# A change to a kernel

A Trainium2 kernel in raw Bass. Each change is traced through the code before it is run; then its result is given, and at the end why.

## The inputs

From the reference program:

~~~python
kernel_name = 'mk_cond_resid_d2_seqx_r4_6b83bc'
~~~

The reference program's inputs, by name, type and shape:

~~~text
x: float32 [16, 256, 256]
cond_8: float32 [16, 8]
L0_cond_W_up: float32 [8, 512, 256]
L0_cond_b_up: float32 [8, 512]
L0_cond_W_gate: float32 [8, 512, 256]
L0_cond_b_gate: float32 [8, 512]
L0_cond_W_down: float32 [8, 256, 512]
L0_cond_b_down: float32 [8, 256]
L1_cond_skill_gate: float32 [8, 256, 1024]
L1_cond_skill_up: float32 [8, 256, 1024]
L1_cond_skill_down: float32 [8, 1024, 256]
L1_cond_shared_gate: float32 [256, 1024]
L1_cond_shared_up: float32 [256, 1024]
L1_cond_shared_down: float32 [1024, 256]
~~~

## The kernel

This version passes the check below.

~~~python
from contextlib import ExitStack
import concourse.bass as bass
from concourse import mybir
P = 128
ALU = mybir.AluOpType
ACT = mybir.ActivationFunctionType
F32 = mybir.dt.float32
F32R = mybir.dt.float32r
I32 = mybir.dt.int32
U32 = mybir.dt.uint32
NUM_MOE_LAYERS = 12
MIX = 1.0 / NUM_MOE_LAYERS
PLAN = [("S", 0), ("S", 1), ("A", 0), ("A", 1), ("S", 2), ("A", 2), ("A", 3),
        ("L", 0), ("L", 1), ("B", 0), ("B", 1), ("S", 3), ("B", 2), ("B", 3)]
LAST_PLAN = [step for step in PLAN if step[0] != "L"]
NPOS = len(PLAN)
LAG = 2
GATE, UP, DOWN = range(3)
PIECES = 12
SPLIT_AT = {0: [2], 1: [3], 2: [4], 3: [5], 5: [6], 6: [7], 7: [8], 8: [9], 9: [10], 10: [11], 11: [12]}
LAST_SPLIT_AT = {0: [2], 1: [3], 2: [4], 3: [5], 4: [6], 5: [7], 6: [8], 7: [9], 8: [10], 9: [11]}
AHEAD = 1
SHARED_PIECES = 6
BLK = 32
X_BATCH, UP_BATCH, GATE_BATCH, DOWN_BATCH = 0, 1, 3, 5
BATCHES = 7
BATCH_AT = {0: 0, 1: 1, 2: 2, 3: 3, 4: 4, 6: 5, 7: 6}
def kernel_body(
    nc: bass.Bass,
    x: bass.AP,
    cond: bass.AP,
    up0_w: bass.AP,
    up0_b: bass.AP,
    gate0_w: bass.AP,
    gate0_b: bass.AP,
    down0_w: bass.AP,
    down0_b: bass.AP,
    skill_gate: bass.AP,
    skill_up: bass.AP,
    skill_down: bass.AP,
    shared_gate: bass.AP,
    shared_up: bass.AP,
    shared_down: bass.AP,
    out: bass.AP,
):
    B, S, D = x.shape
    E, H = up0_b.shape
    I = shared_gate.shape[1]
    SC, DC, HC = S // P, D // P, H // P
    HALF = I // 2
    IC = HALF // P
    assert (SC, DC, HC, IC) == (2, 2, 4, 4) and cond.shape == (B, E) and E == 8
    Q = P // BLK
    DQ, HQ = D // Q, H // Q
    def position(b, j):
        return 2 + NPOS * b + j
    def piece(b, m):
        return PIECES * b + m
    def batch(s, i):
        return BATCHES * s + i
    ctx = ExitStack()
    with ctx:
        def sb(name, shape, dt=F32):
            return ctx.enter_context(nc.sbuf_tensor(name, shape, dt))
        def bank(name, shape):
            return ctx.enter_context(nc.psum_tensor(name, shape, F32))
        def sem(name):
            return ctx.enter_context(nc.semaphore(name))
        ident = sb("ident", [P, P])
        ones = sb("ones", [B, P])
        logits = sb("logits", [B, E])
        top = sb("top", [B, 8])
        top_at = sb("top_at", [B, 8], U32)
        neg_max = sb("neg_max", [B, 1])
        exps = sb("exps", [B, 8])
        exp_sum = sb("exp_sum", [B, 1])
        exp_inv = sb("exp_inv", [B, 1])
        probs = sb("probs", [B, 2])
        pair_sum = sb("pair_sum", [B, 1])
        pair_inv = sb("pair_inv", [B, 1])
        pair_w = sb("pair_w", [B, 2])
        pair_w2 = sb("pair_w2", [B, 2])
        choice = sb("choice", [B, 2])
        choice_diag = sb("choice_diag", [B, B, 2])
        weight = sb("weight", [B, 2])
        weight_diag = sb("weight_diag", [B, B, 2])
        route = sb("route", [P, B, 2])
        expert = sb("expert", [P, B, 2], I32)
        bias_rows = sb("bias_rows", [E * HC, 2, P])
        bias_down_rows = sb("bias_down_rows", [E, D])
        bias_up = sb("bias_up", [P, E * HC])
        bias_gate = sb("bias_gate", [P, E * HC])
        bias_down = sb("bias_down", [P, E * DC])
        x_raw = sb("x_raw", [P, S // BLK, DQ])
        up0_raw = sb("up0_raw", [P, H // BLK, DQ])
        gate0_raw = sb("gate0_raw", [P, H // BLK, DQ])
        down0_raw = sb("down0_raw", [P, D // BLK, HQ])
        turned = [sb(f"turned{r}", [P, H]) for r in range(2)]
        xT = sb("xT", [P, DC, S])
        xT_hi, xT_lo = sb("xT_hi", [P, DC, S], F32R), sb("xT_lo", [P, DC, S], F32R)
        up0_hi, up0_lo = sb("up0_hi", [P, DC, H], F32R), sb("up0_lo", [P, DC, H], F32R)
        gate0_hi, gate0_lo = sb("gate0_hi", [P, DC, H], F32R), sb("gate0_lo", [P, DC, H], F32R)
        down0_hi, down0_lo = sb("down0_hi", [P, HC, D], F32R), sb("down0_lo", [P, HC, D], F32R)
        x1T = sb("x1T", [P, DC, S])
        x1_hi, x1_lo = sb("x1_hi", [P, DC, S], F32R), sb("x1_lo", [P, DC, S], F32R)
        raw = [[sb(f"raw{r}_{k}", [P, DC * HALF]) for k in ("gate", "up", "down")] for r in range(2)]
        w_hi = [[sb(f"w_hi{r}_{k}", [P, DC * HALF], F32R) for k in ("gate", "up", "down")] for r in range(4)]
        w_lo = [[sb(f"w_lo{r}_{k}", [P, DC * HALF], F32R) for k in ("gate", "up", "down")] for r in range(4)]
        act_out = sb("act_out", [P, 2, 2, S])
        hidden = sb("hidden", [P, 2, 2, S])
        h_hi = [sb(f"h_hi{r}", [P, 2, S], F32R) for r in range(2)]
        h_lo = [sb(f"h_lo{r}", [P, 2, S], F32R) for r in range(2)]
        y = sb("y", [P, SC, D])
        gate_ps = [bank(f"gate_ps{r}", [P, 2, S]) for r in range(2)]
        up_ps = [bank(f"up_ps{r}", [P, 2, S]) for r in range(2)]
        sum0_ps = [bank(f"sum0_ps{r}", [P, 512]) for r in range(2)]
        out_ps = [bank(f"out_ps{r}", [P, 512]) for r in range(2)]
        s_ident0 = sem("ident_zeroed")
        s_ident = sem("ident_ready")
        s_cond = sem("cond_loaded")
        s_bias = sem("bias_loaded")
        s_chain = sem("vector_chain")
        s_top = sem("top_ready")
        s_exp = sem("exps_ready")
        s_top_at = sem("top_at_ready")
        s_diag = sem("choice_diag_ready")
        s_spread = sem("choices_spread")
        s_wdiag = sem("weight_diag_ready")
        s_wspread = sem("weights_spread")
        s_expert = sem("experts_ready")
        s_biasT = sem("bias_transposed")
        s_x = sem("x_loaded")
        s_w0 = [sem(f"layer0_{k}_loaded") for k in ("gate", "up", "down")]
        s_raw = [[sem(f"raw{r}_{k}_loaded") for k in ("gate", "up", "down")] for r in range(2)]
        s_tr = sem("batch_transposed")
        s_tr_hi = sem("batch_hi_ready")
        s_tr_lo = sem("batch_lo_ready")
        s_shared_hi = sem("shared_piece_hi_ready")
        s_shared_lo = sem("shared_piece_lo_ready")
        s_w_hi = sem("piece_hi_ready")
        s_w_lo = sem("piece_lo_ready")
        s_up0 = sem("first_layer0_up_done")
        s_gu = sem("gate_up_done")
        s_act = sem("act_done")
        s_mul = sem("hidden_done")
        s_h_hi = sem("hidden_hi_ready")
        s_h_lo = sem("hidden_lo_ready")
        s_down = sem("down_done")
        s_act_c0 = sem("last_act_chunk0_done")
        s_mul_c0 = sem("last_hidden_chunk0_done")
        s_h_hi_c0 = sem("last_hidden_chunk0_hi_ready")
        s_h_lo_c0 = sem("last_hidden_chunk0_lo_ready")
        s_x1T = sem("x1T_ready")
        s_x1_hi = sem("x1_hi_ready")
        s_x1_lo = sem("x1_lo_ready")
        s_free = [sem(f"out_bank{r}_read") for r in range(2)]
        s_out = sem("out_stored")
        def half_of(kind, k):
            return k // 2 + (2 if kind == "S" else 0)
        def chunk(r, kind, dc, ic):
            c = dc * HALF + ic * P
            return w_hi[r][kind][:, c:c + P], w_lo[r][kind][:, c:c + P]
        def raw_order(t, kind):
            return t[:, :].rearrange("p (k a c) -> p k c a", c=DC, a=P) if kind == DOWN else t[:, :]
        def split_view(t, kind):
            return t[:, :].rearrange("p (k c a) -> p k c a", c=DC, a=P) if kind == DOWN else t[:, :]
        def sum_cols(sc):
            return out_ps[sc][:, 0:D].rearrange("p (c a) -> p c a", c=DC)
        def y_cols(sc):
            return y[:, sc, :].rearrange("p (a c) -> p c a", c=DC)
        def batch_views(i):
            flat = "p a b -> p (a b)"
            if i == X_BATCH:
                return tuple(t[:, :, :].rearrange(flat) for t in (xT, xT_hi, xT_lo))
            t = turned[i % 2]
            if i < GATE_BATCH:
                return t[:, :], up0_hi[:, i - UP_BATCH, :], up0_lo[:, i - UP_BATCH, :]
            if i < DOWN_BATCH:
                return t[:, :], gate0_hi[:, i - GATE_BATCH, :], gate0_lo[:, i - GATE_BATCH, :]
            k = 2 * (i - DOWN_BATCH)
            return (t[:, :].rearrange("p (k a c) -> p k c a", c=DC, a=P),
                    down0_hi[:, k:k + 2, :].rearrange("p k (c a) -> p k c a", c=DC),
                    down0_lo[:, k:k + 2, :].rearrange("p k (c a) -> p k c a", c=DC))
        def loop(eng, count):
            return nc.Fori(0, count, engines=(eng.engine,), hint_back_edge=True)
        block = ctx.enter_context(nc.Block())
        @block.sync
        def _(sp):
            out_rows = out.rearrange("b (c p) d -> b p c d", c=SC)
            x_blocks = x.rearrange("b (n r) (q k) -> b q r n k", r=BLK, q=Q)
            layer0_blocks = [gate0_w.rearrange("e (n r) (q k) -> e q r n k", r=BLK, q=Q),
                             up0_w.rearrange("e (n r) (q k) -> e q r n k", r=BLK, q=Q),
                             down0_w.rearrange("e (n r) (q k) -> e q r n k", r=BLK, q=Q)]
            layer0_raw = [gate0_raw, up0_raw, down0_raw]
            skill_rows = [skill_gate.rearrange("e (p c) i -> e p c i", p=P),
                          skill_up.rearrange("e (p c) i -> e p c i", p=P),
                          skill_down.rearrange("e (c p) d -> e p c d", p=P)]
            shared_rows = [shared_gate.rearrange("(p c) i -> p c i", p=P),
                           shared_up.rearrange("(p c) i -> p c i", p=P),
                           shared_down.rearrange("(c p) d -> p c d", p=P)]
            def raw_view(r, kind):
                return raw[r][kind][:, :].rearrange("p (c n) -> p c n", c=(IC if kind == DOWN else DC))
            def load_blocks(raw, blocks, at, loaded):
                for q in range(Q):
                    sp.dma_start(raw[q * BLK:(q + 1) * BLK, :, :],
                                 blocks[bass.ds(at, 1), q].rearrange("o r n k -> (o r) n k")).then_inc(loaded, 16)
            def load_x(s):
                load_blocks(x_raw, x_blocks, s, s_x)
            def load_layer0(kind, e):
                load_blocks(layer0_raw[kind], layer0_blocks[kind], e, s_w0[kind])
            def load_piece(m, e):
                h, kind = m // 3, m % 3
                k = h % 2
                rows = skill_rows[kind][bass.ds(e, 1)].rearrange("o p c n -> (o p) c n")
                part = rows[:, k * IC:(k + 1) * IC, :] if kind == DOWN else rows[:, :, k * HALF:(k + 1) * HALF]
                sp.dma_start(raw_view(h % 2, kind), part).then_inc(s_raw[h % 2][kind], 16)
            def pick(s, choice_no):
                return sp.value_load(expert[0:1, bass.ds(s, 1), choice_no:choice_no + 1].rearrange("p a b -> p (a b)"),
                                     min_val=0, max_val=E - 1)
            sp.dma_start(logits[:, :], cond[:, :]).then_inc(s_cond, 16)
            load_x(0)
            sp.dma_start(raw_view(0, GATE), shared_rows[GATE][:, :, 0:HALF]).then_inc(s_raw[0][GATE], 16)
            sp.wait_ge(s_top_at, 1)
            e_a = sp.value_load(top_at[0:1, 0:1], min_val=0, max_val=E - 1)
            for kind in (UP, GATE, DOWN):
                load_layer0(kind, e_a)
            sp.dma_start(raw_view(0, UP), shared_rows[UP][:, :, 0:HALF]).then_inc(s_raw[0][UP], 16)
            sp.dma_start(raw_view(0, DOWN), shared_rows[DOWN][:, 0:IC, :]).then_inc(s_raw[0][DOWN], 16)
            for kind in (GATE, UP):
                sp.dma_start(raw_view(1, kind), shared_rows[kind][:, :, HALF:I]).then_inc(s_raw[1][kind], 16)
            sp.dma_start(raw_view(1, DOWN), shared_rows[DOWN][:, IC:2 * IC, :]).then_inc(s_raw[1][DOWN], 16)
            sp.wait_ge(s_expert, 1)
            e_next = pick(1, 0)
            sp.wait_ge(s_tr, batch(0, X_BATCH) + 1)
            load_x(1)
            sp.wait_ge(s_shared_lo, 1)
            load_piece(0, e_a)
            for kind, last in ((UP, UP_BATCH + 1), (GATE, GATE_BATCH + 1)):
                sp.wait_ge(s_tr, batch(0, last) + 1)
                load_layer0(kind, e_next)
            for m in (1, 2):
                sp.wait_ge(s_shared_lo, m + 1)
                load_piece(m, e_a)
            sp.wait_ge(s_tr, batch(0, DOWN_BATCH + 1) + 1)
            load_layer0(DOWN, e_next)
            for m in range(3, 6):
                sp.wait_ge(s_shared_lo, m + 1)
                load_piece(m, e_a)
            e_b = pick(0, 1)
            for m in (6, 7):
                sp.wait_ge(s_w_lo, piece(0, m - 6) + 1)
                load_piece(m, e_b)
            def store(b):
                sp.wait_ge(s_free[0], b + 2)
                sp.wait_ge(s_free[1], b + 2)
                sp.dma_start(out_rows[bass.ds(b, 1)].rearrange("o p c d -> (o p) c d"), y[:, :, :]).then_inc(s_out, 16)
            def rest_of_b(b):
                e = pick(b, 1)
                for m in range(8, PIECES):
                    sp.wait_ge(s_w_lo, piece(b, m - 6) + 1)
                    load_piece(m, e)
            def sample(b, layer0):
                rest_of_b(b)
                if layer0:
                    e0 = pick(b + 2, 0)
                    sp.wait_ge(s_tr, batch(b + 1, X_BATCH) + 1)
                    load_x(b + 2)
                    sp.wait_ge(s_tr, batch(b + 1, UP_BATCH + 1) + 1)
                    load_layer0(UP, e0)
                    sp.wait_ge(s_tr, batch(b + 1, GATE_BATCH + 1) + 1)
                    load_layer0(GATE, e0)
                    sp.wait_ge(s_tr, batch(b + 1, DOWN_BATCH + 1) + 1)
                    load_layer0(DOWN, e0)
                e_first = pick(b + 1, 0)
                for m in range(6):
                    sp.wait_ge(s_w_lo, piece(b, m + 6) + 1)
                    load_piece(m, e_first)
                e_second = pick(b + 1, 1)
                sp.wait_ge(s_w_lo, piece(b + 1, 0) + 1)
                load_piece(6, e_second)
                store(b)
                sp.wait_ge(s_w_lo, piece(b + 1, AHEAD) + 1)
                load_piece(7, e_second)
            with loop(sp, B - 2) as b:
                sample(b, True)
            sample(B - 2, False)
            rest_of_b(B - 1)
            store(B - 1)
            sp.wait_ge(s_out, 16 * (B + 1))
        @block.gpsimd
        def _(pool):
            pool.sem_inc(s_out, 16)
            nc.gpsimd.memset(ident[:, :], 0.0).then_inc(s_ident0, 1)
            nc.gpsimd.memset(ones[:, :], 1.0).then_inc(s_ident, 1)
            pool.wait_ge(s_ident0, 1)
            nc.gpsimd.affine_select(out=ident[:, :], in_=ident[:, :], compare_op=ALU.not_equal, fill=1.0,
                                    base=0, pattern=[[-1, P]], channel_multiplier=1).then_inc(s_ident, 1)
            for k, bias in enumerate((up0_b, gate0_b)):
                for q in range(Q):
                    pool.dma_start(bias_rows[:, k, q * BLK:(q + 1) * BLK],
                                   bias.rearrange("e (q c r) -> q e c r", q=Q, c=HC)[q]).then_inc(s_bias, 16)
            pool.dma_start(bias_down_rows[:, :], down0_b[:, :]).then_inc(s_bias, 16)
            for m in range(SHARED_PIECES):
                half, kind = m // 3, m % 3
                pool.wait_ge(s_shared_hi, m + 1)
                nc.gpsimd.tensor_tensor(split_view(w_lo[2 + half][kind], kind), raw_order(raw[half][kind], kind),
                                        split_view(w_hi[2 + half][kind], kind).bitcast(F32),
                                        ALU.subtract).then_inc(s_shared_lo, 1)
        @block.scalar
        def _(act):
            def split_hi(m, place, nth, done):
                h, kind = m // 3 % 2, m % 3
                act.wait_ge(s_raw[h][kind], 16 * nth)
                nc.scalar.activation(split_view(w_hi[place][kind], kind), raw_order(raw[h][kind], kind),
                                     ACT.Copy).then_inc(done, 1)
            def split_hi_shared(m):
                split_hi(m, 2 + m // 3, 1, s_shared_hi)
            def split_hi_routed(b, m):
                if m >= PIECES:
                    b, m = b + 1, m - PIECES
                split_hi(m, m // 3 % 2, 2 * b + m // 6 + 2, s_w_hi)
            def transposed_hi(s, i):
                act.wait_ge(s_tr, batch(s, i) + 1)
                turned_cols, hi, _ = batch_views(i)
                nc.scalar.activation(hi, turned_cols, ACT.Copy).then_inc(s_tr_hi, 1)
            def activate(n, r, kind, k, e, first=False):
                if first:
                    act.wait_ge(s_up0, n + 1)
                else:
                    act.wait_ge(s_gu, n + 1)
                if kind == "L":
                    for c in range(2):
                        ins = nc.scalar.activation(act_out[:, r, c, :], up_ps[r][:, c, :], ACT.Silu,
                                                   bias=bias_up[:, bass.ds(e * HC + 2 * k + c, 1)])
                    ins.then_inc(s_act, 1)
                else:
                    nc.scalar.activation(act_out[:, r, :, :].rearrange("p a b -> p (a b)"),
                                         gate_ps[r][:, :, :].rearrange("p a b -> p (a b)"),
                                         ACT.Gelu_apprx_tanh).then_inc(s_act, 1)
            def hidden_hi(n, r, used=True):
                act.wait_ge(s_mul, n + 1)
                if used:
                    act.wait_ge(s_down, n - 1)
                nc.scalar.activation(h_hi[r][:, :, :].rearrange("p a b -> p (a b)"),
                                     hidden[:, r, :, :].rearrange("p a b -> p (a b)"), ACT.Copy).then_inc(s_h_hi, 1)
            def last_activate(n, r):
                act.wait_ge(s_gu, n + 1)
                for c, done in enumerate((s_act_c0, s_act)):
                    nc.scalar.activation(act_out[:, r, c, :], gate_ps[r][:, c, :],
                                         ACT.Gelu_apprx_tanh).then_inc(done, 1)
            def last_hidden_hi(n, r, b):
                act.wait_ge(s_down, n - 1)
                act.wait_ge(s_mul_c0, b + 1)
                nc.scalar.activation(h_hi[r][:, 0, :], hidden[:, r, 0, :], ACT.Copy).then_inc(s_h_hi_c0, 1)
                act.wait_ge(s_mul, n + 1)
                nc.scalar.activation(h_hi[r][:, 1, :], hidden[:, r, 1, :], ACT.Copy).then_inc(s_h_hi, 1)
            def next_x1_hi(s):
                act.wait_ge(s_x1T, s + 1)
                nc.scalar.activation(x1_hi[:, :, :].rearrange("p a b -> p (a b)"),
                                     x1T[:, :, :].rearrange("p a b -> p (a b)"), ACT.Copy).then_inc(s_x1_hi, 1)
            def evacuate(b, n_last):
                act.wait_ge(s_down, n_last + 1)
                act.wait_ge(s_out, 16 * (b + 1))
                nc.scalar.activation(y_cols(0), sum_cols(0), ACT.Copy).then_inc(s_free[0], 1)
            def pick(s):
                return act.value_load(expert[0:1, bass.ds(s, 1), 0:1].rearrange("p a b -> p (a b)"),
                                      min_val=0, max_val=E - 1)
            act.wait_ge(s_top, 1)
            nc.scalar.activation(exps[:, :], top[:, :], ACT.Exp, bias=neg_max[:, 0:1],
                                 accum_out=exp_sum[:, 0:1]).then_inc(s_exp, 1)
            nc.scalar.preload_act_table(ACT.Silu)
            transposed_hi(0, X_BATCH)
            split_hi_shared(0)
            act.wait_ge(s_expert, 1)
            e0 = pick(0)
            for i in range(UP_BATCH, GATE_BATCH + 1):
                transposed_hi(0, i)
            act.wait_ge(s_free[1], 1)
            activate(0, 0, "L", 0, e0, first=True)
            transposed_hi(0, GATE_BATCH + 1)
            activate(1, 1, "L", 1, e0, first=True)
            for i in range(DOWN_BATCH, BATCHES):
                transposed_hi(0, i)
            split_hi_shared(1)
            for k in range(2):
                hidden_hi(k, k, used=False)
            split_hi_shared(2)
            nc.scalar.preload_act_table(ACT.Gelu_apprx_tanh)
            next_x1_hi(0)
            for m in range(3, SHARED_PIECES):
                split_hi_shared(m)
            split_hi_routed(0, 0)
            with loop(act, B - 1) as b:
                e0 = pick(b + 1)
                split_hi_routed(b, AHEAD)
                for j, (kind, k) in enumerate(PLAN[:-1]):
                    n = position(b, j)
                    activate(n, j % 2, kind, k, e0)
                    hidden_hi(n, j % 2)
                    if j in BATCH_AT:
                        transposed_hi(b + 1, BATCH_AT[j])
                    for m in SPLIT_AT.get(j, ()):
                        split_hi_routed(b, m)
                n, r = position(b, NPOS - 1), (NPOS - 1) % 2
                last_activate(n, r)
                next_x1_hi(b + 1)
                last_hidden_hi(n, r, b)
                evacuate(b, n)
            b = B - 1
            split_hi_routed(b, AHEAD)
            for j, (kind, k) in enumerate(LAST_PLAN[:-1]):
                n = position(b, j)
                activate(n, j % 2, kind, k, None)
                hidden_hi(n, j % 2)
                for m in LAST_SPLIT_AT.get(j, ()):
                    split_hi_routed(b, m)
            n, r = position(b, len(LAST_PLAN) - 1), (len(LAST_PLAN) - 1) % 2
            last_activate(n, r)
            last_hidden_hi(n, r, b)
            evacuate(b, n)
        @block.vector
        def _(dve):
            def split_lo_routed(b, m):
                if m >= PIECES:
                    b, m = b + 1, m - PIECES
                h, kind = m // 3 % 2, m % 3
                dve.wait_ge(s_w_hi, piece(b, m) + 1)
                nc.vector.tensor_tensor(split_view(w_lo[h][kind], kind), raw_order(raw[h][kind], kind),
                                        split_view(w_hi[h][kind], kind).bitcast(F32),
                                        ALU.subtract).then_inc(s_w_lo, 1)
            def transpose_batch(s, i):
                if i >= 3:
                    dve.wait_ge(s_tr_lo, batch(s, i - 2) + 1)
                if i == X_BATCH:
                    dve.wait_ge(s_x, 16 * Q * (s + 1))
                    dst = xT[:, :, :].rearrange("p c (n r) -> p c n r", r=BLK)
                    src = x_raw[:, :, :].rearrange("p n (a c) -> p c n a", c=DC)
                elif i < DOWN_BATCH:
                    kind, dc = (UP, i - UP_BATCH) if i < GATE_BATCH else (GATE, i - GATE_BATCH)
                    dve.wait_ge(s_w0[kind], 16 * Q * (s + 1))
                    raw0 = up0_raw if kind == UP else gate0_raw
                    dst = turned[i % 2][:, :].rearrange("p (c q r) -> p q c r", c=HC, q=Q)
                    src = raw0[:, :, :].rearrange("p (q c) (a k) -> p k q c a", q=Q, k=DC)[:, dc]
                else:
                    dve.wait_ge(s_w0[DOWN], 16 * Q * (s + 1))
                    k = 2 * (i - DOWN_BATCH)
                    dst = turned[i % 2][:, :].rearrange("p (c n r) -> p c n r", c=2, r=BLK)
                    src = down0_raw[:, :, k * BLK:(k + 2) * BLK].rearrange("p n (c a) -> p c n a", c=2)
                nc.vector.transpose(dst, src).then_inc(s_tr, 1)
            def transposed_lo(s, i):
                dve.wait_ge(s_tr_hi, batch(s, i) + 1)
                turned_cols, hi, lo = batch_views(i)
                nc.vector.tensor_tensor(lo, turned_cols, hi.bitcast(F32), ALU.subtract).then_inc(s_tr_lo, 1)
            def multiply(n, r, kind, k, b, e, first=False):
                dve.wait_ge(s_act, n + 1)
                if first:
                    dve.wait_ge(s_gu, n + 1)
                flat = "p a b -> p (a b)"
                if kind == "L":
                    for c in range(2):
                        ins = nc.vector.scalar_tensor_tensor(
                            out=hidden[:, r, c, :], in0=gate_ps[r][:, c, :],
                            scalar=bias_gate[:, bass.ds(e * HC + 2 * k + c, 1)], in1=act_out[:, r, c, :],
                            op0=ALU.add, op1=ALU.mult)
                    ins.then_inc(s_mul, 1)
                elif kind == "S":
                    nc.vector.tensor_tensor(hidden[:, r, :, :].rearrange(flat), up_ps[r][:, :, :].rearrange(flat),
                                            act_out[:, r, :, :].rearrange(flat), ALU.mult).then_inc(s_mul, 1)
                else:
                    nc.vector.scalar_tensor_tensor(
                        out=hidden[:, r, :, :].rearrange(flat), in0=act_out[:, r, :, :].rearrange(flat),
                        scalar=route[:, bass.ds(b, 1), "AB".index(kind):"AB".index(kind) + 1].rearrange(flat),
                        in1=up_ps[r][:, :, :].rearrange(flat), op0=ALU.mult, op1=ALU.mult).then_inc(s_mul, 1)
            def hidden_lo(n, r):
                dve.wait_ge(s_h_hi, n + 1)
                flat = "p a b -> p (a b)"
                nc.vector.tensor_tensor(h_lo[r][:, :, :].rearrange(flat), hidden[:, r, :, :].rearrange(flat),
                                        h_hi[r][:, :, :].rearrange(flat).bitcast(F32), ALU.subtract).then_inc(s_h_lo, 1)
            def last_multiply(n, r, b):
                for c, (ready, value, done) in enumerate(((s_act_c0, b + 1, s_mul_c0), (s_act, n + 1, s_mul))):
                    dve.wait_ge(ready, value)
                    nc.vector.scalar_tensor_tensor(
                        out=hidden[:, r, c, :], in0=act_out[:, r, c, :],
                        scalar=route[:, bass.ds(b, 1), 1:2].rearrange("p a b -> p (a b)"),
                        in1=up_ps[r][:, c, :], op0=ALU.mult, op1=ALU.mult).then_inc(done, 1)
            def last_hidden_lo(n, r, b):
                for c, (ready, value, done) in enumerate(((s_h_hi_c0, b + 1, s_h_lo_c0), (s_h_hi, n + 1, s_h_lo))):
                    dve.wait_ge(ready, value)
                    nc.vector.tensor_tensor(h_lo[r][:, c, :], hidden[:, r, c, :], h_hi[r][:, c, :].bitcast(F32),
                                            ALU.subtract).then_inc(done, 1)
            def next_x1T(s, n, e):
                dve.wait_ge(s_down, n + 1)
                for dc in range(DC):
                    ins = nc.vector.scalar_tensor_tensor(
                        out=x1T[:, dc, :], in0=sum0_ps[dc][:, 0:S],
                        scalar=bias_down[:, bass.ds(e + dc * E, 1)],
                        in1=xT[:, dc, :], op0=ALU.add, op1=ALU.add)
                ins.then_inc(s_x1T, 1)
            def next_x1_lo(s):
                dve.wait_ge(s_x1_hi, s + 1)
                flat = "p a b -> p (a b)"
                nc.vector.tensor_tensor(x1_lo[:, :, :].rearrange(flat), x1T[:, :, :].rearrange(flat),
                                        x1_hi[:, :, :].rearrange(flat).bitcast(F32), ALU.subtract).then_inc(s_x1_lo, 1)
            def evacuate(b, n_last):
                dve.wait_ge(s_down, n_last + 1)
                dve.wait_ge(s_out, 16 * (b + 1))
                nc.vector.tensor_copy(y_cols(1), sum_cols(1)).then_inc(s_free[1], 1)
            def pick(s):
                return dve.value_load(expert[0:1, bass.ds(s, 1), 0:1].rearrange("p a b -> p (a b)"),
                                      min_val=0, max_val=E - 1)
            links = [0]
            def chained(ins):
                links[0] += 1
                ins.then_inc(s_chain, 1)
                dve.wait_ge(s_chain, links[0])
            dve.wait_ge(s_cond, 16)
            chained(nc.vector.max(top[:, :], logits[:, :]))
            nc.vector.tensor_scalar(neg_max[:, :], top[:, 0:1], -1.0, None, ALU.mult).then_inc(s_top, 1)
            nc.vector.max_index(top_at[:, :], top[:, :], logits[:, :]).then_inc(s_top_at, 1)
            dve.wait_ge(s_top_at, 1)
            chained(nc.vector.tensor_copy(choice[:, :], top_at[:, 0:2]))
            def diagonal(dst, src):
                return nc.vector.tensor_tensor(dst[:, :, :],
                                               src[:, :].rearrange("p (o c) -> p o c", o=1).to_broadcast([B, B, 2]),
                                               ident[0:B, 0:B].rearrange("p (b o) -> p b o", o=1).to_broadcast([B, B, 2]),
                                               ALU.mult)
            dve.wait_ge(s_ident, 2)
            diagonal(choice_diag, choice).then_inc(s_diag, 1)
            dve.wait_ge(s_exp, 1)
            chained(nc.vector.reciprocal(exp_inv[:, :], exp_sum[:, :]))
            dve.wait_ge(s_spread, 1)
            nc.vector.tensor_copy(expert[:, :, :].rearrange("p b c -> p (b c)"), sum0_ps[1][:, 0:2 * B]).then_inc(s_expert, 1)
            chained(nc.vector.tensor_scalar(probs[:, :], exps[:, 0:2], exp_inv[:, 0:1], None, ALU.mult))
            chained(nc.vector.tensor_tensor(pair_sum[:, :], probs[:, 0:1], probs[:, 1:2], ALU.add))
            chained(nc.vector.reciprocal(pair_inv[:, :], pair_sum[:, :]))
            chained(nc.vector.tensor_scalar(pair_w[:, :], probs[:, :], pair_inv[:, 0:1], None, ALU.mult))
            chained(nc.vector.tensor_scalar(pair_w2[:, :], pair_w[:, :], 1.0 - MIX, None, ALU.mult))
            chained(nc.vector.scalar_tensor_tensor(out=weight[:, :], in0=pair_w[:, :], scalar=MIX, in1=pair_w2[:, :],
                                                   op0=ALU.mult, op1=ALU.add))
            diagonal(weight_diag, weight).then_inc(s_wdiag, 1)
            transpose_batch(0, X_BATCH)
            transposed_lo(0, X_BATCH)
            dve.wait_ge(s_wspread, 1)
            nc.vector.tensor_copy(route[:, :, :].rearrange("p b c -> p (b c)"), out_ps[0][:, 0:2 * B]).then_inc(s_free[0], 1)
            dve.wait_ge(s_expert, 1)
            e0 = pick(0)
            for first in (UP_BATCH, GATE_BATCH):
                for i in range(first, first + 2):
                    transpose_batch(0, i)
                for i in range(first, first + 2):
                    transposed_lo(0, i)
                if first == UP_BATCH:
                    dve.wait_ge(s_biasT, 1)
                    nc.vector.tensor_copy(bias_up[:, :], out_ps[1][:, 0:E * HC])
                    nc.vector.tensor_copy(bias_gate[:, :], out_ps[1][:, P:P + E * HC])
                    nc.vector.tensor_copy(bias_down[:, :], out_ps[1][:, 2 * P:2 * P + E * DC]).then_inc(s_free[1], 1)
            for i in range(DOWN_BATCH, BATCHES):
                transpose_batch(0, i)
            dve.wait_ge(s_free[1], 1)
            for k in range(2):
                multiply(k, k, "L", k, None, e0, first=True)
                transposed_lo(0, DOWN_BATCH + k)
            for k in range(2):
                hidden_lo(k, k)
            next_x1T(0, 1, e0)
            next_x1_lo(0)
            dve.wait_ge(s_free[0], 1)
            split_lo_routed(0, 0)
            x1_at = PLAN.index(("L", 1)) + LAG + 1
            with loop(dve, B - 1) as b:
                e0 = pick(b + 1)
                split_lo_routed(b, AHEAD)
                for j, (kind, k) in enumerate(PLAN[:-1]):
                    n = position(b, j)
                    if j == x1_at:
                        next_x1T(b + 1, position(b, j - LAG - 1), e0)
                    multiply(n, j % 2, kind, k, b, e0)
                    if j in BATCH_AT:
                        transpose_batch(b + 1, BATCH_AT[j])
                    for m in SPLIT_AT.get(j - 1, ()):
                        split_lo_routed(b, m)
                    hidden_lo(n, j % 2)
                    if j in BATCH_AT:
                        transposed_lo(b + 1, BATCH_AT[j])
                n, r = position(b, NPOS - 1), (NPOS - 1) % 2
                last_multiply(n, r, b)
                last_hidden_lo(n, r, b)
                next_x1_lo(b + 1)
                evacuate(b, n)
            b = B - 1
            split_lo_routed(b, AHEAD)
            for j, (kind, k) in enumerate(LAST_PLAN[:-1]):
                n = position(b, j)
                multiply(n, j % 2, kind, k, b, None)
                for m in LAST_SPLIT_AT.get(j - 1, ()):
                    split_lo_routed(b, m)
                hidden_lo(n, j % 2)
            n, r = position(b, len(LAST_PLAN) - 1), (len(LAST_PLAN) - 1) % 2
            last_multiply(n, r, b)
            last_hidden_lo(n, r, b)
            evacuate(b, n)
        @block.tensor
        def _(pe):
            def three_passes(ps, w, m, first, last):
                nc.tensor.matmul(ps, w[0], m[0], start=first, stop=False)
                nc.tensor.matmul(ps, w[0], m[1], start=False, stop=False)
                return nc.tensor.matmul(ps, w[1], m[0], start=False, stop=last)
            def gate_up(n, r, kind, k):
                pe.wait_ge(s_mul, n - 1)
                for c in range(2):
                    for ps, what in ((gate_ps, GATE), (up_ps, UP)):
                        for dc in range(DC):
                            if kind == "L":
                                col = slice((2 * k + c) * P, (2 * k + c + 1) * P)
                                hi, lo = (gate0_hi, gate0_lo) if what == GATE else (up0_hi, up0_lo)
                                w = hi[:, dc, col], lo[:, dc, col]
                                m = xT_hi[:, dc, :], xT_lo[:, dc, :]
                            else:
                                w = chunk(half_of(kind, k), what, dc, 2 * (k % 2) + c)
                                m = x1_hi[:, dc, :], x1_lo[:, dc, :]
                            ins = three_passes(ps[r][:, c, :], w, m, dc == 0, dc == DC - 1)
                ins.then_inc(s_gu, 1)
            def down(n, r, kind, k, first, last, b=None):
                if not last:
                    pe.wait_ge(s_h_lo, n + 1)
                if kind == "L":
                    for c in range(2):
                        hc = 2 * k + c
                        for dc in range(DC):
                            col = slice(dc * P, (dc + 1) * P)
                            ins = three_passes(sum0_ps[dc][:, 0:S],
                                               (down0_hi[:, hc, col], down0_lo[:, hc, col]),
                                               (h_hi[r][:, c, :], h_lo[r][:, c, :]),
                                               hc == 0, hc == HC - 1)
                else:
                    if first:
                        for sc in range(SC):
                            for dc in range(DC):
                                nc.tensor.matmul(out_ps[sc][:, dc * P:(dc + 1) * P], x1T[:, dc, sc * P:(sc + 1) * P],
                                                 ident[:, :], is_transpose=True, start=(dc == 0), stop=False,
                                                 skip_group_check=True)
                    place = half_of(kind, k)
                    for c in range(2):
                        if last:
                            pe.wait_ge(*((s_h_lo_c0, b + 1) if c == 0 else (s_h_lo, n + 1)))
                        at = (2 * (k % 2) + c) * D
                        w = w_hi[place][DOWN][:, at:at + D], w_lo[place][DOWN][:, at:at + D]
                        for sc in range(SC):
                            col = slice(sc * P, (sc + 1) * P)
                            h = h_hi[r][:, c, col], h_lo[r][:, c, col]
                            ps = out_ps[sc][:, 0:D]
                            for a, (i1, i2) in enumerate(((0, 0), (0, 1), (1, 0))):
                                ins = nc.tensor.matmul(ps, h[i1], w[i2], start=False,
                                                       stop=(last and c == 1 and a == 2), skip_group_check=True)
                ins.then_inc(s_down, 1)
            pe.wait_ge(s_ident, 2)
            pe.wait_ge(s_diag, 1)
            nc.tensor.matmul(sum0_ps[1][:, 0:2 * B], ones[:, :], choice_diag[:, :, :].rearrange("p a b -> p (a b)"),
                             start=True, stop=True).then_inc(s_spread, 1)
            pe.wait_ge(s_wdiag, 1)
            nc.tensor.matmul(out_ps[0][:, 0:2 * B], ones[:, :], weight_diag[:, :, :].rearrange("p a b -> p (a b)"),
                             start=True, stop=True).then_inc(s_wspread, 1)
            pe.wait_ge(s_bias, 16 * (2 * Q + 1))
            for c in range(2):
                nc.tensor.transpose(out_ps[1][:, c * P:c * P + E * HC], bias_rows[:, c, :], ident[0:E * HC, 0:E * HC])
            for dc in range(DC):
                at = 2 * P + dc * E
                ins = nc.tensor.transpose(out_ps[1][:, at:at + E],
                                          bias_down_rows[:, :].rearrange("e (p c) -> e c p", c=DC)[:, dc, :],
                                          ident[0:E, 0:E])
            ins.then_inc(s_biasT, 1)
            for ps, hi, lo, first, done in ((up_ps, up0_hi, up0_lo, UP_BATCH, s_up0),
                                            (gate_ps, gate0_hi, gate0_lo, GATE_BATCH, s_gu)):
                for dc in range(DC):
                    pe.wait_ge(s_tr_lo, batch(0, first + dc) + 1)
                    for r in range(2):
                        for c in range(2):
                            col = slice((2 * r + c) * P, (2 * r + c + 1) * P)
                            for a, (w, m) in enumerate(((hi, xT_hi), (hi, xT_lo), (lo, xT_hi))):
                                ins = nc.tensor.matmul(ps[r][:, c, :], w[:, dc, col], m[:, dc, :],
                                                       start=(dc == 0 and c == 0 and a == 0),
                                                       stop=(dc == DC - 1 and a == 2), skip_group_check=True)
                        if dc == DC - 1:
                            ins.then_inc(done, 1)
            pe.wait_ge(s_expert, 1)
            for k in range(2):
                pe.wait_ge(s_tr_lo, batch(0, DOWN_BATCH + k) + 1)
                down(k, k, "L", k, False, False)
            pe.wait_ge(s_shared_lo, 2)
            def sample(b, plan, layer0):
                steps = len(plan)
                pe.wait_ge(s_x1_lo, b + 1)
                for j in range(steps + LAG):
                    if j < steps:
                        kind, k = plan[j]
                        if kind in "AB" and k % 2 == 0:
                            pe.wait_ge(s_w_lo, piece(b, 6 * (kind == "B") + 3 * (k // 2) + UP) + 1)
                        if (kind, k) == ("S", 2):
                            pe.wait_ge(s_shared_lo, 5)
                        if kind == "L" and k == 0:
                            pe.wait_ge(s_tr_lo, batch(b + 1, GATE_BATCH + 1) + 1)
                        gate_up(position(b, j), j % 2, kind, k)
                    if j >= LAG:
                        kind, k = plan[j - LAG]
                        if kind in "AB" and k % 2 == 0:
                            pe.wait_ge(s_w_lo, piece(b, 6 * (kind == "B") + 3 * (k // 2) + DOWN) + 1)
                        if kind == "S" and k % 2 == 0:
                            pe.wait_ge(s_shared_lo, 3 * (k // 2) + DOWN + 1)
                        if kind == "L" and k == 0:
                            pe.wait_ge(s_tr_lo, batch(b + 1, DOWN_BATCH + 1) + 1)
                            pe.wait_ge(s_x1T, b + 1)
                        if j == LAG:
                            pe.wait_ge(s_free[0], b + 1)
                            pe.wait_ge(s_free[1], b + 1)
                        down(position(b, j - LAG), j % 2, kind, k, j == LAG, j == steps + LAG - 1, b)
            with loop(pe, B - 1) as b:
                sample(b, PLAN, True)
            sample(B - 1, LAST_PLAN, False)
_INS = ['x', 'cond_8', 'L0_cond_W_up', 'L0_cond_b_up', 'L0_cond_W_gate', 'L0_cond_b_gate', 'L0_cond_W_down',
        'L0_cond_b_down', 'L1_cond_skill_gate', 'L1_cond_skill_up', 'L1_cond_skill_down', 'L1_cond_shared_gate',
        'L1_cond_shared_up', 'L1_cond_shared_down']
def kernel(**inputs):
    import numpy as _np
    import concourse.bacc as _bacc
    from concourse import mybir as _mybir
    from concourse.bass_utils import run_bass_kernel_spmd as _run
    nc = _bacc.Bacc("TRN2", target_bir_lowering=False, num_devices=1)
    arrays, args = {}, []
    for name in _INS:
        a = _np.ascontiguousarray(inputs[name])
        arrays[f"in_{name}_dram"] = a
        args.append(nc.dram_tensor(f"in_{name}_dram", a.shape, _mybir.dt.from_np(a.dtype), kind="ExternalInput").ap())
    shape = arrays["in_x_dram"].shape
    args.append(nc.dram_tensor("out_dram", shape, _mybir.dt.float32, kind="ExternalOutput").ap())
    kernel_body(nc, *args)
    r = _run(nc, [arrays], core_ids=[0])
    return r.results[0]["out_dram"]
~~~

## The check

Each version is built for the chip and then run in the instruction-level simulator with its race detector on. The run must end, and the outputs must be finite and agree with the reference within bounds. A version can fail by a data race, a semaphore race, a deadlock, NaN or inf, wrong values, a read of memory that it has not written, or a refusal by the build. The simulator fills memory that was never written with NaN and refuses most reads of bytes that still belong to an earlier tile. The race detector takes semaphore waits and drains, with what follows from them, as order. Queue order serves between TensorE's matmuls and transposes, except in the row-tile case below; on another engine it does not order a compute instruction's write after an earlier compute instruction's read, whatever the distance. It also counts as data races, when nothing orders them, two engines on one PSUM bank and 32-partition quadrant, reads included; two matmuls from different row tiles of one tiling mode into one bank and quadrant; and two Pool instructions in which different Q7 cores both read or both write the same 16 partitions, the cores being counted from each operand's start partition. A wait on an engine's compute instruction covers its earlier compute instructions. Most reads of SBUF or PSUM bytes last written under another tensor's name are refused, padding included.

## Change 1, to the kernel above

~~~diff
--- before.py
+++ after.py
@@ -21,6 +21,7 @@
 LAST_SPLIT_AT = {0: [2], 1: [3], 2: [4], 3: [5], 4: [6], 5: [7], 6: [8], 7: [9], 8: [10], 9: [11]}
 AHEAD = 1
 SHARED_PIECES = 6
+WARM_LOADS, WARM_HIDDEN, WARM_X1 = 16, 8, 10
 BLK = 32
 X_BATCH, UP_BATCH, GATE_BATCH, DOWN_BATCH = 0, 1, 3, 5
 BATCHES = 7
@@ -373,17 +374,16 @@
             split_hi_shared(0)
             act.wait_ge(s_expert, 1)
             e0 = pick(0)
-            for i in range(UP_BATCH, GATE_BATCH + 1):
+            for i in range(UP_BATCH, DOWN_BATCH):
                 transposed_hi(0, i)
             act.wait_ge(s_free[1], 1)
-            activate(0, 0, "L", 0, e0, first=True)
-            transposed_hi(0, GATE_BATCH + 1)
-            activate(1, 1, "L", 1, e0, first=True)
+            for k in range(2):
+                activate(k, k, "L", k, e0, first=True)
             for i in range(DOWN_BATCH, BATCHES):
                 transposed_hi(0, i)
+            hidden_hi(0, 0, used=False)
             split_hi_shared(1)
-            for k in range(2):
-                hidden_hi(k, k, used=False)
+            hidden_hi(1, 1, used=False)
             split_hi_shared(2)
             nc.scalar.preload_act_table(ACT.Gelu_apprx_tanh)
             next_x1_hi(0)
@@ -544,23 +544,24 @@
             nc.vector.tensor_copy(route[:, :, :].rearrange("p b c -> p (b c)"), out_ps[0][:, 0:2 * B]).then_inc(s_free[0], 1)
             dve.wait_ge(s_expert, 1)
             e0 = pick(0)
-            for first in (UP_BATCH, GATE_BATCH):
-                for i in range(first, first + 2):
-                    transpose_batch(0, i)
-                for i in range(first, first + 2):
-                    transposed_lo(0, i)
-                if first == UP_BATCH:
-                    dve.wait_ge(s_biasT, 1)
-                    nc.vector.tensor_copy(bias_up[:, :], out_ps[1][:, 0:E * HC])
-                    nc.vector.tensor_copy(bias_gate[:, :], out_ps[1][:, P:P + E * HC])
-                    nc.vector.tensor_copy(bias_down[:, :], out_ps[1][:, 2 * P:2 * P + E * DC]).then_inc(s_free[1], 1)
-            for i in range(DOWN_BATCH, BATCHES):
+            for i in (UP_BATCH, UP_BATCH + 1):
+                transpose_batch(0, i)
+            for i in (UP_BATCH, UP_BATCH + 1):
+                transposed_lo(0, i)
+            for i in (GATE_BATCH, GATE_BATCH + 1):
+                transpose_batch(0, i)
+            dve.wait_ge(s_biasT, 1)
+            nc.vector.tensor_copy(bias_up[:, :], out_ps[1][:, 0:E * HC])
+            nc.vector.tensor_copy(bias_gate[:, :], out_ps[1][:, P:P + E * HC])
+            nc.vector.tensor_copy(bias_down[:, :], out_ps[1][:, 2 * P:2 * P + E * DC]).then_inc(s_free[1], 1)
+            for i in (GATE_BATCH, GATE_BATCH + 1):
+                transposed_lo(0, i)
+            for i in (DOWN_BATCH, DOWN_BATCH + 1):
                 transpose_batch(0, i)
             dve.wait_ge(s_free[1], 1)
             for k in range(2):
                 multiply(k, k, "L", k, None, e0, first=True)
                 transposed_lo(0, DOWN_BATCH + k)
-            for k in range(2):
                 hidden_lo(k, k)
             next_x1T(0, 1, e0)
             next_x1_lo(0)
@@ -653,6 +654,16 @@
                                 ins = nc.tensor.matmul(ps, h[i1], w[i2], start=False,
                                                        stop=(last and c == 1 and a == 2), skip_group_check=True)
                 ins.then_inc(s_down, 1)
+            def biases_to_columns():
+                pe.wait_ge(s_bias, 16 * (2 * Q + 1))
+                for c in range(2):
+                    nc.tensor.transpose(out_ps[1][:, c * P:c * P + E * HC], bias_rows[:, c, :], ident[0:E * HC, 0:E * HC])
+                for dc in range(DC):
+                    at = 2 * P + dc * E
+                    ins = nc.tensor.transpose(out_ps[1][:, at:at + E],
+                                              bias_down_rows[:, :].rearrange("e (p c) -> e c p", c=DC)[:, dc, :],
+                                              ident[0:E, 0:E])
+                ins.then_inc(s_biasT, 1)
             pe.wait_ge(s_ident, 2)
             pe.wait_ge(s_diag, 1)
             nc.tensor.matmul(sum0_ps[1][:, 0:2 * B], ones[:, :], choice_diag[:, :, :].rearrange("p a b -> p (a b)"),
@@ -660,15 +671,10 @@
             pe.wait_ge(s_wdiag, 1)
             nc.tensor.matmul(out_ps[0][:, 0:2 * B], ones[:, :], weight_diag[:, :, :].rearrange("p a b -> p (a b)"),
                              start=True, stop=True).then_inc(s_wspread, 1)
-            pe.wait_ge(s_bias, 16 * (2 * Q + 1))
-            for c in range(2):
-                nc.tensor.transpose(out_ps[1][:, c * P:c * P + E * HC], bias_rows[:, c, :], ident[0:E * HC, 0:E * HC])
-            for dc in range(DC):
-                at = 2 * P + dc * E
-                ins = nc.tensor.transpose(out_ps[1][:, at:at + E],
-                                          bias_down_rows[:, :].rearrange("e (p c) -> e c p", c=DC)[:, dc, :],
-                                          ident[0:E, 0:E])
-            ins.then_inc(s_biasT, 1)
+            def keep_warm(count):
+                for _ in range(count):
+                    nc.tensor.matmul(out_ps[0][:, 3 * P:4 * P], ident[:, :], ident[:, :], start=True, stop=True)
+            keep_warm(WARM_LOADS)
             for ps, hi, lo, first, done in ((up_ps, up0_hi, up0_lo, UP_BATCH, s_up0),
                                             (gate_ps, gate0_hi, gate0_lo, GATE_BATCH, s_gu)):
                 for dc in range(DC):
@@ -682,10 +688,14 @@
                                                        stop=(dc == DC - 1 and a == 2), skip_group_check=True)
                         if dc == DC - 1:
                             ins.then_inc(done, 1)
+                if ps is up_ps:
+                    biases_to_columns()
+            keep_warm(WARM_HIDDEN)
             pe.wait_ge(s_expert, 1)
             for k in range(2):
                 pe.wait_ge(s_tr_lo, batch(0, DOWN_BATCH + k) + 1)
                 down(k, k, "L", k, False, False)
+            keep_warm(WARM_X1)
             pe.wait_ge(s_shared_lo, 2)
             def sample(b, plan, layer0):
                 steps = len(plan)
~~~

### Trace

1. The hunks, in order.
- Constants `WARM_LOADS, WARM_HIDDEN, WARM_X1 = 16, 8, 10`.
- ScalarE prologue: `transposed_hi(0, 4)` moves ahead of both `activate` calls; `hidden_hi(0, 0)` moves ahead of `split_hi_shared(1)`. Touches `s_tr`, `s_tr_hi`, `s_up0`, `s_mul`, `s_h_hi`, `s_shared_hi`.
- VectorE prologue: the three bias copies out of `out_ps[1]` move behind `transpose_batch(0, 3)` and `(0, 4)`; `hidden_lo(k, k)` joins the `multiply` loop. Touches `s_biasT`, `s_free[1]`, `s_tr_lo`, `s_h_lo`.
- TensorE: the bias transposes become `biases_to_columns()`, with the same body (`s_bias`, `out_ps[1]`, `s_biasT`).
- TensorE: new `keep_warm`, fp32 matmuls of `ident` by `ident` into `out_ps[0][:, 3 * P:4 * P]`; 16 of them follow the `s_wspread` matmul.
- TensorE: `biases_to_columns()` after the up matmuls, 8 warm matmuls after the gate matmuls, 10 after the two `down` calls.

2. Operands of `keep_warm`. `out_ps[0]` is `[P, 512]` fp32, 2 KiB per partition, one bank. Columns 384:512 lie inside it. The output is 128 partitions by 128 columns, all four quadrants. `ident` is written by the Pool `memset` and `affine_select`, and `pe.wait_ge(s_ident, 2)` stands before the first warm matmul. Both inputs are SBUF fp32 and the output is PSUM; the operands are legal and initialised.

3. Who else touches the bank of `out_ps[0]` in the prologue? In TensorE program order:
- `nc.tensor.matmul(out_ps[0][:, 0:2 * B], ones[:, :], weight_diag...).then_inc(s_wspread, 1)`
- immediately `keep_warm(WARM_LOADS)`, 16 matmuls into `out_ps[0][:, 384:512]`, with no wait in the function or before the call.

On VectorE:
- `dve.wait_ge(s_wspread, 1)`
- `nc.vector.tensor_copy(route[...], out_ps[0][:, 0:2 * B]).then_inc(s_free[0], 1)`

The copy reads all 128 partitions, columns 0:2B, of the same bank.

4. Does anything order the copy against the 16 warm matmuls? First direction, warm matmuls before the copy. The copy's wait is `s_wspread >= 1`, incremented by the spread matmul, which comes before the warm matmuls. A wait covers an engine's earlier instructions, not its later ones. VectorE's earlier waits are `s_cond`, `s_chain`, `s_top_at`, `s_ident`, `s_exp`, `s_spread`, `s_x` and `s_tr_hi >= 1`. The only TensorE increment among them is `s_spread`, earlier still. `s_tr_hi >= 1` comes from ScalarE, which at that point has waited only on `s_top` and `s_tr`, both from VectorE. No chain leads from a warm matmul to the copy.

Second direction, the copy before the warm matmuls. TensorE's waits so far are `s_ident >= 2`, `s_diag >= 1`, `s_wdiag >= 1`. `s_wdiag` is incremented by `diagonal(weight_diag, weight)`, which VectorE issues before the copy, and the copy itself depends on the matmul behind that wait. `pe.wait_ge(s_free[0], b + 1)` appears only inside `sample` at `j == LAG`. The removed block took `pe.wait_ge(s_bias, ...)` with it, a DMA semaphore with no link to the copy. The next TensorE wait, `s_tr_lo >= batch(0, 1) + 1 = 2`, does follow the copy on VectorE, but it stands after the 16 matmuls.

The columns are disjoint, 0:2B against 384:512. The Trainium skill, "PSUM — Partial Sum Buffer", states that two engines on one bank and quadrant collide even at different addresses, and that guarding goes by bank and quadrant. The check counts the same pairing as a data race. A TensorE write and a VectorE read of one bank, on all four quadrants, have no order between them.

5. Data effect of `start=True` in the warm matmuls. It clears the written bits of the bank, not the data, so the spread weights in columns 0:2B stay. The accumulation in `down(..., first=True)` opens with its own `start=(dc == 0)` after all warm matmuls in TensorE queue order, and no warm matmul runs inside the loop. Values are unaffected by the bits.

6. `keep_warm(WARM_HIDDEN)` and `keep_warm(WARM_X1)`. By then TensorE has waited on `s_tr_lo >= 2`, incremented by `transposed_lo(0, 1)`, a VectorE instruction later than the `route` copy; that wait covers the copy. The next foreign reader of the bank is ScalarE's `evacuate`, behind `s_down >= n_last + 1`, a later matmul. These two groups are ordered on both sides.

7. Can the new order deadlock around the biases? TensorE: up matmuls wait for `s_tr_lo >= 2` and `>= 3`, then `biases_to_columns()` waits for `s_bias >= 16 * 9 = 144` (8 + 1 Pool DMAs) and raises `s_biasT`. VectorE: transposes 1, 2; lo 1, 2 (`s_tr_lo` = 3); `transpose_batch(0, 3)` waits `s_tr_lo >= 2`, `(0, 4)` waits `>= 3`, both met; then `s_biasT >= 1`, which needs only `s_tr_lo` = 3. The bias copies raise `s_free[1]` to 1. ScalarE raises `s_tr_hi` to 5 after `s_tr` = 5, before its `s_free[1]` wait, so lo 3 and lo 4 proceed and the gate matmuls get `s_tr_lo` 4 and 5. No cycle here.

8. The hidden chain. VectorE: transposes 5, 6 (waits `s_tr_lo >= 4`, `>= 5`, met, protecting `turned[1]` and `turned[0]`); `multiply(0)` needs `s_act >= 1`, `s_gu >= 1`; `transposed_lo(0, 5)` needs `s_tr_hi >= 6`; `hidden_lo(0, 0)` needs `s_h_hi >= 1`. ScalarE: two `activate` calls behind `s_up0` 1 and 2, `transposed_hi` 5 and 6 behind `s_tr` 6 and 7, then `hidden_hi(0, 0)` behind `s_mul >= 1`. Then `split_hi_shared(1)` waits on a DMA only, and `hidden_hi(1, 1)` needs `s_mul >= 2`, which VectorE reaches after `hidden_lo(0, 0)`. Each wait is met in turn. The increment order per semaphore is unchanged, so the counts keep their meaning.

9. `out_ps[1]` and the bias tiles. VectorE's reads follow `s_biasT`; TensorE's next write to that bank follows `pe.wait_ge(s_free[1], b + 1)`. ScalarE reads `bias_up` after `act.wait_ge(s_free[1], 1)`, and VectorE reads `bias_gate` after `dve.wait_ge(s_free[1], 1)`. On the gate and up banks, `multiply(0)` reads `gate_ps[0]` after `s_gu >= 1`, while TensorE goes on in `gate_ps[1]`, another bank.

10. Weighing. Steps 6 to 9 close. Step 4 does not: the 16 matmuls of `keep_warm(WARM_LOADS)` and the VectorE copy into `route` share the bank of `out_ps[0]` with no semaphore path in either direction. The absence of order holds on every schedule and is met in the prologue, before any other changed code could fail. The forecast is a data race reported as a PSUM bank conflict.

Verdict before the run: it fails with a data race (chance of passing: 4 in 100).

### Result

The version failed with a data race.

~~~text
PsumBankConflict: PSUM bank conflict (core 0): DVE READ(out_ps0) and the earlier PE WRITE(out_ps0) both use PSUM bank 6, partitions 0-31, and nothing orders them: the earlier instruction is PE instruction #12 and engine DVE is only synchronized with PE instructions through #2.
Prior Instruction I-1483 :  PE Matmult out=[dt.float32@out_ps0_set+384:[[512, 128], [1, 128]]] in=[dt.float32@ident_set:[[128, 128], [1, 128]], dt.float32@ident_set:[[128, 128], [1, 128]]] start_tensor_calc=True stop_tensor_calc=True tile_size=(128, 128) tile_position=(0, 0) 
Current Instruction I-1019 : DVE TensorCopy wait:S[weights_spread]>=1 out=[dt.float32@route_set:[[32, 128], [1, 32]]] in=[dt.float32@out_ps0_set:[[512, 128], [1, 32]]]  update:S[out_bank0_read]++1
~~~

## Trying a fix

Step 4 found this. PE instruction #12 is a warm matmul at out_ps0+384; the DVE TensorCopy into route waits on weights_spread, and DVE is synchronized with PE only through #2. A wait on s_free[0], raised by that copy, before keep_warm(WARM_LOADS) supplies the order.

~~~diff
--- before.py
+++ after.py
@@ -675,4 +675,5 @@
                 for _ in range(count):
                     nc.tensor.matmul(out_ps[0][:, 3 * P:4 * P], ident[:, :], ident[:, :], start=True, stop=True)
+            pe.wait_ge(s_free[0], 1)
             keep_warm(WARM_LOADS)
             for ps, hi, lo, first, done in ((up_ps, up0_hi, up0_lo, UP_BATCH, s_up0),
~~~

The copy raises s_free[0] to 1, so all 16 warm matmuls now follow its read. The new wait cannot close a cycle: the copy needs s_wspread, already raised in TensorE order, and the x transpose and split, which need no later TensorE work. Later increments of s_free[0] come from evacuate, behind s_down, hence after the wait. The later warm groups were ordered already. What remains is a second fault in the reordered hidden or bias chain that the first one hid. Chance of passing: 93 in 100.

The patched version passed the check.

The run passed, so in the simulator the one added wait is enough; the patched version was not run on a chip. The patch cures the fault and adds no more order than that bank needs. It gives up an overlap: the 16 warm matmuls can no longer run during the load, transpose and split of x that precede the copy. The run reported no other fault, and no hunk was run alone.

## Why change 1 failed

The rule is in the message and in the Trainium skill, "PSUM — Partial Sum Buffer": two engines on one bank and quadrant need an order, disjoint columns included. The earlier passing kernel wrote that bank again only in `sample`, behind `pe.wait_ge(s_free[0], b + 1)`.

A chip would be harmed whenever the two accesses overlap: that page reports a `PSUM_COLLISION` error and mostly wrong data for the reader, here the routing weights.

The trace in hindsight. The forecast was right. Steps 3 and 4 decided it: they named the pair of accesses and found no path in either direction. The patched version keeps the reordering of steps 7 to 9 unchanged, so those closures hold in the simulator. It also keeps the second and third warm groups of step 6 in `out_ps[0]` as the change wrote them, and they passed; the new wait stands before them too, but `s_tr_lo >= 2` already put them after the copy.

To carry over. When dummy matmuls are added to keep TensorE warm, list every VectorE and ScalarE access to their PSUM bank in the 32-partition quadrants that they write, whatever the columns, and find the chain of waits or drains that puts each access before or after them.
